# A change to a kernel

A Trainium2 kernel in raw Bass. Each change is traced through the code before it is run; then its result is given, and at the end why.

## The kernel

This version passes the check below. Parts that the changes do not touch are left out, as marked.

~~~python
from contextlib import ExitStack
import numpy as np
import concourse.bass as bass
from concourse import mybir
P = 128
F32 = mybir.dt.float32
BF16 = mybir.dt.bfloat16
ALU = mybir.AluOpType
ACT = mybir.ActivationFunctionType
AX = mybir.AxisListType
ds = bass.ds
BANK = 512
# ... lines 13 to 24 left out
def adaln_mamba_moe(nc, t, out, dbg=None):
    B, T, C = t["x"].shape
    KC = C // P
    DI = t["WinT"].shape[1] // 2
    ND = DI // P
    NS = t["A_log"].shape[1]
    DTR = t["WdtT"].shape[0]
    TAPS = t["conv_w"].shape[1]
    NT = T // P
    NTA = B * NT
    CH = T // BANK
    NE = t["smha_sim"].shape[1]
    HD = t["qkv"].shape[3]
    IM = t["w1"].shape[2]
    KI = IM // P
    QKV = 3 * HD
    SCALE = float(HD) ** -0.5
    TPC = BANK // P
    PARTS = 3
# ... lines 44 to 49 stand in the diff
        in_use = []
        def sem(name):
            in_use.append(nc.alloc_semaphore(name=name))
            return in_use[-1]
        def retire_semaphores():
            nc.clear_and_free_semaphores(list(in_use))
            in_use.clear()
            nc.all_engine_barrier()
        def sb(ctx, name, shape, dt=F32):
# ... lines 59 to 64 stand in the diff
        ident = sb(whole, "ident", [P, P])
        a_neg = sb(whole, "a_neg", [P, ND, NS])
        simn = sb(whole, "simn", [P, 2, KC, NE])
        sig = sb(whole, "sig", [P, 2, NE])
        chan = sb(whole, "chan", [P, ND, TAPS + 3])
        sel = sb(whole, "sel", [KB, GRP], BF16)
        root = sb(whole, "root", [P, len(LOG1P)])
        st = sb(whole, "st", [P, NTA * 6])
        mean = sb(whole, "mean", [P, NTA])
        rstd = sb(whole, "rstd", [P, NTA])
# ... lines 75 to 78 left out
        with ExitStack() as ph:
            c_col = sb(ph, "c_col", [P, B, KC])
            c_silu = sb(ph, "c_silu", [P, B, KC])
            c_bc = sb(ph, "c_bc", [P, B * KC, P])
# ... lines 83 to 87 left out
            gsign = sb(ph, "gsign", [P, B, C])
            gmag = sb(ph, "gmag", [P, B, C])
            ones = sb(ph, "ones", [P, P])
            a_exp = sb(ph, "a_exp", [P, ND, NS])
            ps_mod = psum(ph, "ps_mod", [P, 6, BANK])
            ps_sim = psum(ph, "ps_sim", [P, BANK])
            u_in, u_bc, u_small, u_root = sem("su_in"), sem("su_cbc"), sem("su_small"), sem("su_root")
            u_ident, u_dve, u_silu, u_mm, u_sim, u_act = (sem("su_ident"), sem("su_dve"), sem("su_silu"),
                                                          sem("su_mm"), sem("su_sim"), sem("su_act"))
            block = ph.enter_context(nc.Block())
            @block.sync
            def _(sp):
                for b in range(B):
                    for k in range(KC):
                        sp.dma_start(c_col[:, b, k:k + 1],
                                     t["c"][b, k * P:(k + 1) * P].unsqueeze(1)).then_inc(u_in, 16)
                sp.dma_start(wmod[:], t["wmod"].rearrange("(k p) n -> p k n", p=P)).then_inc(u_in, 16)
                for s, name in enumerate(("smha", "moe")):
                    sp.dma_start(sims[:, s], t[name + "_sim"].rearrange("(k p) e -> p k e", p=P)).then_inc(u_small, 16)
                    sp.dma_start(gates[:, s, :], t[name + "_gates"].partition_broadcast(P)).then_inc(u_small, 16)
                sp.dma_start(a_exp[:], t["A_log"].rearrange("(m p) n -> p m n", p=P)).then_inc(u_small, 16)
                for v, name in enumerate(("norm_w", "ln1_w", "ln1_b", "ln2_w", "ln2_b")):
                    sp.dma_start(vec[:, v, :], t[name].partition_broadcast(P)).then_inc(u_bc, 16)
                sp.dma_start(chan[:, :, 0:TAPS], t["conv_w"].rearrange("(m p) k -> p m k", p=P)).then_inc(u_bc, 16)
                for v, name in enumerate(("conv_b", "b_dt", "Dp")):
# ... lines 113 to 118 stand in the diff
                nc.gpsimd.memset(ident[:], 0.0).then_inc(u_ident, 1)
                nc.gpsimd.memset(sel[:], 0.0).then_inc(u_ident, 1)
                for i, (_, shift, _) in enumerate(LOG1P):
                    nc.gpsimd.memset(root[:, i:i + 1], shift).then_inc(u_root, 1)
                pool.wait_ge(u_ident, 2)
                nc.gpsimd.affine_select(out=ident[:], in_=ident[:], compare_op=ALU.not_equal, fill=1.0, base=0,
                                        pattern=[[-1, P]], channel_multiplier=1).then_inc(u_ident, 1)
                for k in range(PARTS):
                    pool.wait_ge(u_ident, 3 + k)
                    nc.gpsimd.affine_select(out=sel[:], in_=sel[:], compare_op=ALU.not_equal, fill=1.0,
                                            base=-k * GRP, pattern=[[-1, GRP]],
                                            channel_multiplier=1).then_inc(u_ident, 1)
            @block.scalar
            def _(act):
                act.wait_ge(u_in, 16 * (B * KC + 1))
                nc.scalar.activation(c_silu[:], c_col[:], ACT.Silu).then_inc(u_silu, 1)
                act.wait_ge(u_small, 16 * 5)
                nc.scalar.activation(sig[:], gates[:], ACT.Sigmoid).then_inc(u_act, 1)
                nc.scalar.activation(sims2[:], sims[:], ACT.Square).then_inc(u_act, 1)
                nc.scalar.activation(a_neg[:], a_exp[:], ACT.Exp).then_inc(u_act, 1)
                act.wait_ge(u_sim, 1)
                nc.scalar.activation(simr[:, 0], ps_sim[:, 0:2 * NE].rearrange("p (s e) -> p s e", s=2),
                                     ACT.Sqrt).then_inc(u_act, 1)
            @block.tensor
            def _(pe):
                pe.wait_ge(u_dve, 2)
                for b in range(B):
                    for n in range(3):
                        for k in range(KC):
                            last = nc.tensor.matmul(ps_mod[:, b * 3 + n, :], c_bc[:, b * KC + k, :],
                                                    wmod[:, k, n * BANK:(n + 1) * BANK],
                                                    start=(k == 0), stop=(k == KC - 1))
                last.then_inc(u_mm, 1)
                pe.wait_ge(u_act, 2)
                for s in range(2):
                    for k in range(KC):
                        last = nc.tensor.matmul(ps_sim[:, s * NE:(s + 1) * NE], ones[:], sims2[:, s, k, :],
                                                start=(k == 0), stop=(k == KC - 1))
                last.then_inc(u_sim, 1)
            @block.vector
            def _(dve):
                nc.vector.memset(ones[:], 1.0).then_inc(u_dve, 1)
                dve.wait_ge(u_silu, 1)
                nc.vector.tensor_copy(c_bc[:], c_silu[:].rearrange("p b k -> p (b k)").unsqueeze(2)
                                      .to_broadcast([P, B * KC, P])).then_inc(u_dve, 1)
                dve.wait_ge(u_mm, 1)
                nc.vector.tensor_copy(mod[:].rearrange("p b s c -> p (b s c)"),
# ... lines 166 to 172 left out
                for g in (GA, GB):
                    then(nc.vector.tensor_scalar(gsign[:], mod[:, :, g, :], 0.0, 2.0, ALU.is_ge, ALU.mult))
                    then(nc.vector.tensor_scalar_add(gsign[:], gsign[:], -1.0))
                    then(nc.vector.tensor_tensor(gmag[:], gsign[:], mod[:, :, g, :], ALU.mult))
                    then(nc.vector.scalar_tensor_tensor(out=mod[:, :, g, :], in0=gmag[:], scalar=0.25, in1=gsign[:],
                                                        op0=ALU.max, op1=ALU.mult))
                then(nc.vector.tensor_scalar_add(mod[:, :, CA, :], mod[:, :, CA, :], 1.0))
                then(nc.vector.tensor_scalar_add(mod[:, :, CB, :], mod[:, :, CB, :], 1.0))
                dve.wait_ge(u_act, 4)
                then(nc.vector.tensor_scalar_mul(a_neg[:], a_neg[:], -1.0))
                then(nc.vector.tensor_scalar_max(simr[:, 1], simr[:, 0], 1e-12))
                then(nc.vector.reciprocal(simr[:, 2], simr[:, 1]))
                then(nc.vector.tensor_tensor(simn[:], sims[:], simr[:, 2].unsqueeze(2).to_broadcast([P, 2, KC, NE]),
# ... lines 186 to 213 stand in the diff
                    nc.vector.tensor_tensor(diff[:, lo:hi], mean0, mean1, ALU.subtract).then_inc(s_mv, 1)
                    nc.vector.tensor_tensor(mean[:, lo:hi], mean0, mean1, ALU.add).then_inc(s_mv, 1)
                    nc.vector.tensor_tensor(std[:, lo:hi], cv0, cv1, ALU.add).then_inc(s_mv, 1)
                    dve.wait_ge(s_mv, 3)
                    nc.vector.scalar_tensor_tensor(out=diff[:, lo:hi], in0=diff[:, lo:hi], scalar=0.25,
                                                   in1=diff[:, lo:hi], op0=ALU.mult, op1=ALU.mult).then_inc(s_mv, 1)
                    nc.vector.tensor_scalar_mul(mean[:, lo:hi], mean[:, lo:hi], 0.5).then_inc(s_mv, 1)
                    nc.vector.tensor_scalar(std[:, lo:hi], std[:, lo:hi], 1.0 / C, EPS_LN,
                                            ALU.mult, ALU.add).then_inc(s_mv, 1)
                    dve.wait_ge(s_mv, 6)
                    nc.vector.tensor_tensor(std[:, lo:hi], std[:, lo:hi], diff[:, lo:hi], ALU.add).then_inc(s_ve, 1)
                    dve.wait_ge(s_sd, 1)
                    nc.vector.reciprocal(rstd[:, lo:hi], std[:, lo:hi]).then_inc(s_rs, 1)
                @block.scalar
                def _(act):
                    act.wait_ge(s_ve, 1)
                    nc.scalar.activation(std[:, lo:hi], std[:, lo:hi], ACT.Sqrt).then_inc(s_sd, 1)
        def modulated_norm(tag, src, dst, lo, dst_lo, b, shift, gain, ssq_too):
            with ExitStack() as ph:
                junk = [sb(ph, f"{tag}_junk{p}", [P, C]) for p in range(2)]
                s_c, s_h, s_q = (sem(f"{tag}_{n}") for n in ("centred", "h", "sq"))
# ... lines 235 to 249 stand in the diff
                        act.sem_inc(s_q, 2)
                        with act.Fori(0, NT - 1, 2) as i:
                            for p in range(2):
                                act.wait_ge(s_h, i + p + 1)
                                act.wait_ge(s_q, i + p + 1)
                                nc.scalar.activation(junk[p][:], tile(dst, i + p + dst_lo), ACT.Square,
                                                     accum_out=ssq[:, ds(i + lo + p, 1)]).then_inc(s_q, 1)
# ... lines 257 to 292 stand in the diff
                                nc.vector.scalar_tensor_tensor(out=nb[p][:], in0=tile(src, i + p + src_lo),
                                                               scalar=rnorm[:, ds(i + lo + p, 1)], in1=w,
                                                               op0=ALU.mult, op1=ALU.mult).then_inc(s_nb, 1)
# ... lines 296 to 348 stand in the diff
                        srows = slice((glo - lo + src_lo) * C, (glo - lo + src_lo + NT) * C)
                        if k:
                            pool.wait_ge(s_g, 2 * k)
                        nc.gpsimd.tensor_tensor(gsrc[:].rearrange("p (t c) -> p t c", c=C),
                                                src[:, srows].rearrange("p (t c) -> p t c", c=C),
                                                g.unsqueeze(1).to_broadcast([P, NT, C]), ALU.mult).then_inc(s_g, 1)
                        pool.wait_ge(s_g, 2 * k + 1)
                        nc.gpsimd.tensor_tensor(resid[:, rows], resid[:, rows], gsrc[:], ALU.add).then_inc(s_g, 1)
        def gating(tag, psl):
            which = 0 if tag == "n1" else 1
            with ExitStack() as ph:
# ... lines 360 to 366 left out
                s_d, s_a, s_x, s_r = sem(tag + "_gd"), sem(tag + "_ga"), sem(tag + "_gx"), sem(tag + "_rank")
# ... lines 368 to 372 left out
                def _(pool):
                    for e in range(NE):
                        nc.gpsimd.memset(rank[:, e:e + 1], float(NE - e)).then_inc(s_r, 1)
                @block.scalar
                def _(act):
                    nc.scalar.activation(red[:, 0, :], ssq[:], ACT.Sqrt).then_inc(s_a, 1)
                    act.wait_ge(s_x, 1)
                    nc.scalar.activation(l2[:], l2[:], ACT.Exp).then_inc(s_a, 1)
                @block.vector
                def _(dve):
# ... lines 383 to 390 left out
                    then(nc.vector.tensor_tensor(lg[:], psl[:, 0:NTA * NE].rearrange("p (t e) -> p t e", e=NE),
                                                 rnorm[:].unsqueeze(2).to_broadcast([P, NTA, NE]), ALU.mult))
                    then(nc.vector.tensor_tensor(lg[:], lg[:], sig[:, which, :].unsqueeze(1)
                                                 .to_broadcast([P, NTA, NE]), ALU.subtract))
                    dve.wait_ge(s_r, NE)
                    for k in range(2):
# ... lines 397 to 399 left out
                        then(nc.vector.tensor_tensor(key[:], one[:], rank[:].unsqueeze(1)
                                                     .to_broadcast([P, NTA, NE]), ALU.mult))
                        then(nc.vector.tensor_reduce(red[:, 3, :], key[:], AX.X, ALU.max))
                        then(nc.vector.tensor_tensor(one[:] if k else mask[:], key[:], per_token(3), ALU.is_equal))
                        if k == 0:
                            then(nc.vector.scalar_tensor_tensor(out=l2[:], in0=mask[:], scalar=-1e4, in1=lg[:],
                                                                op0=ALU.mult, op1=ALU.add))
                    then(nc.vector.tensor_tensor(mask[:], mask[:], one[:], ALU.add))
                    then(nc.vector.tensor_scalar(red[:, 4, :], red[:, 1, :], 0.0, None, ALU.is_le))
                    then(nc.vector.tensor_tensor(mask[:], mask[:], per_token(4), ALU.mult))
# ... lines 410 to 412 left out
                    then(nc.vector.tensor_scalar_max(red[:, 5, :], red[:, 1, :], 0.0))
                    nc.vector.tensor_tensor(l2[:], lg[:], per_token(5), ALU.subtract).then_inc(s_x, 1)
                    dve.wait_ge(s_a, 2)
                    then(nc.vector.tensor_tensor(l2[:], l2[:], mask[:], ALU.mult))
                    then(nc.vector.tensor_reduce(red[:, 3, :], l2[:], AX.X, ALU.add))
                    then(nc.vector.reciprocal(red[:, 4, :], red[:, 3, :]))
                    then(nc.vector.tensor_tensor(out_w, l2[:], per_token(4), ALU.mult))
# ... lines 420 to 426 stand in the diff
                    h = sb(ph, f"h{b}", [P, NT * C])
                    modulated_norm(f"m{b}", resid, h, lo, 0, b, SA, CA, True)
                    transposed(f"t{b}", NT, lo, h, 0, xnT, 0, vec[:, 0, :], None, "rms",
                               gate=[(mod[:, b, GA, :], lo)])
                u = sb(seq, f"u{b}", [P, ND, T])
                XW = T + TAPS
                xd = sb(seq, f"xd{b}", [P, ND, XW])
                parts = sb(seq, f"parts{b}", [KB, 2 * NG, T], BF16)
                with ExitStack() as ph:
# ... lines 436 to 448 left out
                    ps = psum(ph, f"psx{b}", [P, 2 * CH, BANK])
                    (s_w, s_mm, s_xm, s_zero, s_cv, s_u, s_dt, s_bc, s_dtc, s_sp, s_rep, s_x, s_ab, s_ex, s_rl, s_sq,
                     s_d) = (sem(f"c{b}_{n}") for n in
                             ("w", "mm", "xm", "zero", "cv", "u", "dt", "bc", "dtc", "sp", "rep", "x", "ab", "ex",
# ... lines 453 to 455 left out
                        at = 2 * (v % CH)
                        return m, ps[:, at:at + 2, :], xd[:, m, hf * UW:(hf + 1) * UW]
                    def two(buf):
                        return buf.rearrange("p (c n) -> p c n", c=2)
                    block = ph.enter_context(nc.Block())
                    @block.sync
                    def _(sp):
                        sp.dma_start(win[:], t["WinT"][:, 0:DI].rearrange("(k p) n -> p k n", p=P)).then_inc(s_w, 16)
                        sp.dma_start(wx[:], t["WxT"].rearrange("(k p) n -> p k n", p=P)).then_inc(s_w, 16)
                        sp.dma_start(wdt[:], t["WdtT"]).then_inc(s_w, 16)
                        sp.wait_ge(s_sp, 4 * CH)
                        for k in range(PARTS):
                            for g in range(2 * NG):
                                sp.dma_start(parts[k * GRP:(k + 1) * GRP, g, :],
                                             split[g * GRP:(g + 1) * GRP, k, :]).then_inc(s_rep, 16)
                        sp.wait_ge(s_rep, 16 * PARTS * 2 * NG)
                    @block.tensor
                    def _(pe):
                        pe.wait_ge(s_w, 16 * 3)
                        for m in range(ND):
                            for c in range(CH):
# ... lines 477 to 479 left out
                                for k in range(KC):
                                    last = nc.tensor.matmul(ps[:, step % (2 * CH), :], win[:, k, m * P:(m + 1) * P],
                                                            xnT[:, k, c * BANK:(c + 1) * BANK],
                                                            start=(k == 0), stop=(k == KC - 1))
                                last.then_inc(s_mm, 1)
                        for m in range(ND):
# ... lines 486 to 488 left out
                            for c in range(CH):
                                last = nc.tensor.matmul(ps[0:DTR, c, :], wx[:, m, 0:DTR],
                                                        u[:, m, c * BANK:(c + 1) * BANK],
                                                        start=(m == 0), stop=(m == ND - 1))
                                if m == ND - 1:
                                    last.then_inc(s_dt, 1)
                            for c in range(CH):
                                last = nc.tensor.matmul(ps[0:2 * NS, CH + c, :], wx[:, m, DTR:DTR + 2 * NS],
                                                        u[:, m, c * BANK:(c + 1) * BANK],
                                                        start=(m == 0), stop=(m == ND - 1))
                                if m == ND - 1:
                                    last.then_inc(s_bc, 1)
                        pe.wait_ge(s_dtc, CH)
                        for v in range(NV):
# ... lines 503 to 505 left out
                            for j in range(2):
# ... lines 507 to 510 left out
                                last = nc.tensor.matmul(x[:, j, :], wdt[:, m * P:(m + 1) * P],
                                                        dt[:, c * BANK:(c + 1) * BANK], start=True, stop=True)
                            last.then_inc(s_x, 1)
                    @block.scalar
                    def _(act):
# ... lines 516 to 519 left out
                        for m in range(ND):
                            for c in range(CH):
                                act.wait_ge(s_mm, m * CH + c + 1)
                                nc.scalar.activation(xd[:, m, c * BANK + TAPS - 1:(c + 1) * BANK + TAPS - 1],
                                                     ps[:, (m * CH + c) % (2 * CH), :], ACT.Copy).then_inc(s_xm, 1)
# ... lines 525 to 527 left out
                        for c in range(CH):
                            act.wait_ge(s_dt, c + 1)
                            nc.scalar.activation(dt[:, c * BANK:(c + 1) * BANK], ps[0:DTR, c, :],
                                                 ACT.Copy).then_inc(s_dtc, 1)
                        for v in range(NV):
# ... lines 533 to 535 left out
                            if v >= 2:
                                act.wait_ge(s_d, (v - 2) * (NQ + 1) + 1)
                                act.wait_ge(s_sq, (v - 1) * NQ)
# ... lines 539 to 543 left out
                            for i in range(NQ):
                                k = v * NQ + i
                                if k >= 3:
                                    act.wait_ge(s_d, (k - 3) // NQ * (NQ + 1) + (k - 3) % NQ + 1)
                                    act.wait_ge(s_sq, k - 2)
                                nc.scalar.activation(square[k % 3][:], e[:], ACT.Square, bias=root[:, i:i + 1],
                                                     scale=LOG1P[i][0]).then_inc(s_sq, 1)
                    @block.vector
                    def _(dve):
                        nc.vector.memset(xd[:, :, 0:TAPS - 1], 0.0).then_inc(s_zero, 1)
                        dve.wait_ge(s_zero, 1)
                        for m in range(ND):
                            dve.wait_ge(s_xm, (m + 1) * CH)
                            nc.vector.tensor_scalar(u[:, m, :], xd[:, m, 0:T], chan[:, m, 0:1], None,
                                                    ALU.mult).then_inc(s_cv, 1)
                            for k in range(1, TAPS):
                                dve.wait_ge(s_cv, TAPS * m + k)
                                nc.vector.scalar_tensor_tensor(out=u[:, m, :], in0=xd[:, m, k:k + T],
                                                               scalar=chan[:, m, k:k + 1], in1=u[:, m, :],
                                                               op0=ALU.mult, op1=ALU.add).then_inc(s_cv, 1)
                        for c in range(CH):
# ... lines 565 to 569 left out
                            nc.vector.tensor_tensor(rest[:], values, split[:, 0, cols], ALU.subtract).then_inc(s_sp, 1)
# ... lines 571 to 573 left out
                            nc.vector.tensor_tensor(split[:, 2, cols], rest[:], split[:, 1, cols],
                                                    ALU.subtract).then_inc(s_sp, 1)
                        for v in range(NV):
# ... lines 577 to 579 left out
                            nc.vector.tensor_scalar(two(delta), x, chan[:, m, TAPS + 1:TAPS + 2], 0.0,
                                                    ALU.add, ALU.max).then_inc(s_rl, 1)
                            dve.wait_ge(s_ex, v + 1)
                            for i in range(NQ):
                                dve.wait_ge(s_sq, v * NQ + i + 1)
                                if v or i:
                                    dve.wait_ge(s_d, done + i)
                                nc.vector.scalar_tensor_tensor(out=poly[:], in0=square[(v * NQ + i) % 3][:],
                                                               scalar=LOG1P[i][2], in1=poly[:] if i else ex[v % 2][:],
                                                               op0=ALU.add, op1=ALU.mult).then_inc(s_d, 1)
# ... lines 590 to 592 left out
                with ExitStack() as ph:
                    HB = 2
# ... lines 595 to 610 left out
                    def _(pe):
# ... lines 612 to 620 left out
                        def accumulate(c, n, q, f, first=False, final=False):
                            pe.wait_ge(s_hc, (c * NS + n) * NU + 2 * NU + f + 1)
                            for j in range(HB):
                                last = nc.tensor.matmul(ps_y[:, f * HB + j, :], ident[:], hc[q][f][:, j, :],
# ... lines 625 to 682 left out
                    def _(pool):
                        pool.sem_inc(s_acc, 2 * NU)
                        with pool.Fori(0, CH) as c:
                            with pool.Fori(0, NS - 1, 2) as n:
                                for q in range(2):
                                    k = c * NS + n + q
                                    for f in range(NU):
                                        pool.wait_ge(s_scan, k * ND + ND + (f + 1) * HB)
                                        pool.wait_ge(s_cc, k + 2)
                                        pool.wait_ge(s_acc, k * NU + f + 1)
                                        nc.gpsimd.tensor_tensor(hc[q][f][:], hst[q][f][:],
                                                                cbc[q][:].unsqueeze(1).to_broadcast([P, HB, BANK]),
                                                                ALU.mult).then_inc(s_hc, 1)
# ... lines 696 to 733 left out
                with ExitStack() as ph:
# ... lines 735 to 745 left out
                    def _(sp):
                        sp.dma_start(wz[:], t["WinT"][:, DI:2 * DI].rearrange("(k p) n -> p k n", p=P)).then_inc(s_w, 16)
                        sp.dma_start(wo[:], t["WoutT"].rearrange("(m p) n -> p m n", p=P)).then_inc(s_w, 16)
                    @block.tensor
                    def _(pe):
                        pe.wait_ge(s_w, 32)
                        with pe.Fori(0, CH) as c:
                            for m in range(ND):
                                pe.wait_ge(s_zs, c * ND + m + 1)
                                for k in range(KC):
                                    last = nc.tensor.matmul(psz[:, m, :], wz[:, k, m * P:(m + 1) * P],
# ... lines 757 to 760 left out
                            for i in range(TPC):
                                if i % TPB == 0:
                                    pe.wait_ge(s_x, c * NB + i // TPB + 1)
                                for m in range(ND):
                                    last = nc.tensor.matmul(pso[:, i, :], yg[:, m, i * P:(i + 1) * P], wo[:, m, :],
# ... lines 766 to 769 left out
                    def _(act):
                        act.sem_inc(s_zs, ND)
                        act.sem_inc(s_yg, ND)
                        with act.Fori(0, CH) as c:
                            for m in range(ND):
                                act.wait_ge(s_z, c * ND + m + 1)
                                act.wait_ge(s_yg, c * ND + m + 1)
                                nc.scalar.activation(zs[:, m, :], psz[:, m, :], ACT.Silu).then_inc(s_zs, 1)
# ... lines 778 to 796 left out
                    def _(pool):
                        with pool.Fori(0, CH) as c:
                            for n in range(NB):
                                pool.wait_ge(s_x, c * NB + n + 1 + NB)
                                rows = resid[:, ds(c * (TPC * C) + (lo + n * TPB) * C, TPB * C)]
                                nc.gpsimd.tensor_tensor(rows, rows, og[:, n * TPB:(n + 1) * TPB, :]
                                                        .rearrange("p t c -> p (t c)"), ALU.add).then_inc(s_r, 1)
            retire_semaphores()
        with ExitStack() as ffn:
# ... lines 806 to 810 left out
            with ExitStack() as att:
# ... lines 812 to 814 left out
                with ExitStack() as pro:
# ... lines 816 to 820 left out
                    with ExitStack() as ph:
# ... lines 822 to 824 left out
                        RING = 4
                        psq = psum(ph, "psq", [P, RING, BANK])
                        pst = [psum(ph, f"q_pst{p}", [P, 2, P]) for p in range(2)]
# ... lines 828 to 830 left out
                        def _(sp):
                            for k in range(KC):
                                for s in range(3):
                                    src = t["qkv"][:, k * P:(k + 1) * P, s, :].rearrange("e p h -> p e h")
                                    sp.dma_start(wq[:, k, :, s * HD:(s + 1) * HD], src).then_inc(s_w, 16)
                        @block.gpsimd
                        def _(pool):
                            pool.sem_inc(s_q, 2 * NE)
                            with pool.Fori(0, NTA - 1, 2) as i:
                                for p in range(2):
                                    pool.wait_ge(s_q, (i + p) * NE + NE)
                                    nc.gpsimd.tensor_copy(nTb[p][:], n1T[:, :, ds((i + p) * P, P)]).then_inc(s_n, 1)
                        @block.tensor
                        def _(pe):
                            def transposes(i, p):
                                pe.wait_ge(s_comb, i * NE + NE + RING)
                                pe.wait_ge(s_a, i + 1)
                                for s in range(2):
                                    last = nc.tensor.transpose(pst[p][:, s, :], acc[p][:, s * HD:(s + 1) * HD],
                                                               ident[:])
                                last.then_inc(s_t, 1)
                            def project(i, p, first=False):
                                pe.wait_ge(s_n, i + 1)
                                for e in range(NE):
                                    pe.wait_ge(s_comb, i * NE + e + 1)
                                    for k in range(KC):
                                        last = nc.tensor.matmul(psq[:, e % RING, 0:QKV], nTb[p][:, k, :],
# ... lines 858 to 888 left out
                        def _(act):
                            act.sem_inc(s_a, 2)
                            with act.Fori(0, NTA - 1, 2) as i:
                                for p in range(2):
                                    act.wait_ge(s_t, i + p + 3)
                                    for s, dst in enumerate((qT, kT)):
                                        nc.scalar.activation(tile(dst, i + p, P), pst[p][:, s, :], ACT.Copy)
                                    nc.scalar.activation(tile(va, i + p, HD), acc[p][:, 2 * HD:QKV],
                                                         ACT.Copy).then_inc(s_a, 1)
                attn = sb(att, "attn", [P, NTA * HD])
                with ExitStack() as ph:
# ... lines 900 to 908 left out
                    pst = [psum(ph, f"a_pst{x}", [P, TPC, P]) for x in range(2)]
# ... lines 910 to 912 left out
                    s_c = [sem(f"a_c{x}") for x in range(2)]
# ... lines 914 to 924 left out
                    def _(pool):
                        nc.gpsimd.memset(cmask[:], 0.0).then_inc(s_mask, 1)
                        pool.wait_ge(s_mask, 1)
                        nc.gpsimd.affine_select(out=cmask[:], in_=cmask[:], compare_op=ALU.is_ge, fill=NEG, base=0,
                                                pattern=[[-1, P]], channel_multiplier=1).then_inc(s_mask, 1)
                        pool.sem_inc(s_s, 2)
                        with pool.Fori(0, NTA - 1, 2) as i:
                            for p in range(2):
                                pool.wait_ge(s_s, i + p + 1)
                                nc.gpsimd.tensor_copy(qs[p][:], tile(qT, i + p, P)).then_inc(s_qs, 1)
                    @block.tensor
                    def _(pe):
                        def scores(b, r):
                            pe.wait_ge(s_qs, b * NT + (r + 1))
                            pe.wait_ge(s_e, b * NT + (r + 1))
                            for c in range(0, (r + 1) * P, BANK):
                                w = min(BANK, (r + 1) * P - c)
                                last = nc.tensor.matmul(pss[:, c:c + w], qs[r % 2][:], kT[:, ds(b * T + c, w)],
                                                        start=True, stop=True)
                            last.then_inc(s_s, 1)
                        def outputs(b, r):
                            pe.wait_ge(s_e, b * NT + (r + 2))
                            for c, (s0, s1) in enumerate(groups[r]):
                                x = (base[r] + c) % 2
                                pe.wait_ge(s_c[x], b * (base[NT] // 2) + ((base[r] + c) // 2 + 1))
                                for s in range(s0, s1):
                                    last = nc.tensor.transpose(pst[x][:, s - s0, :], pb[r % 2][:, s * P:(s + 1) * P],
# ... lines 952 to 957 left out
                            for s in range(r + 1):
                                last = nc.tensor.matmul(pso[r % 2][:, 0:HD], pT[r % 2][:, s, :],
# ... lines 960 to 1020 left out
                with ExitStack() as ph:
# ... lines 1022 to 1027 left out
                    pst = [psum(ph, f"o_pst{p}", [P, BANK]) for p in range(2)]
                    s_w, s_a, s_t, s_c, s_m, s_d = (sem("po_" + n) for n in ("w", "a", "t", "c", "m", "d"))
                    block = ph.enter_context(nc.Block())
                    @block.sync
                    def _(sp):
                        sp.dma_start(wp[:].rearrange("p (e c) -> p e c", c=C),
                                     t["o_proj"].rearrange("e h c -> h e c")).then_inc(s_w, 16)
                    @block.gpsimd
                    def _(pool):
                        pool.sem_inc(s_t, 2)
                        with pool.Fori(0, NTA - 1, 2) as i:
                            for p in range(2):
                                pool.wait_ge(s_t, i + p + 1)
                                nc.gpsimd.tensor_copy(ab[p][:], tile(attn, i + p, HD)).then_inc(s_a, 1)
# ... lines 1042 to 1057 left out
                    def _(act):
                        act.sem_inc(s_c, 2)
                        act.sem_inc(s_m, 2 * NP)
                        with act.Fori(0, NTA - 1, 2) as i:
                            for p in range(2):
                                act.wait_ge(s_t, i + p + 3)
                                act.wait_ge(s_m, i * NP + 2 * NP)
                                nc.scalar.activation(aT[p][:], pst[p][:, 0:P], ACT.Copy).then_inc(s_c, 1)
                    @block.vector
                    def _(dve):
                        dve.sem_inc(s_d, 4 * PER)
                        with dve.Fori(0, NTA - 1, 2) as i:
                            for e in range(NE):
                                n, off = divmod(e * C, BANK)
                                for p in range(2):
                                    dve.wait_ge(s_m, i * NP + (2 * n + p + 1 + 2 * NP))
                                    dve.wait_ge(s_d, i * NE + (2 * e + p - 1 + 4 * PER))
                                    nc.vector.scalar_tensor_tensor(
                                        out=tile(hs, i + p), in0=psp[:, n % 2, p, off:off + C],
                                        scalar=rw[:, 0, ds((i + p) * NE + e, 1)], in1=tile(hs, i + p),
                                        op0=ALU.mult, op1=ALU.add).then_inc(s_d, 1)
# ... lines 1079 to 1085 left out
            with ExitStack() as ph:
# ... lines 1087 to 1096 left out
                def _(sp):
                    for k in range(KC):
                        sp.dma_start(w1[:, k], t["w1"][:, k * P:(k + 1) * P, :]
                                     .rearrange("e p i -> p e i")).then_inc(s_w, 16)
                    for k in range(KI):
                        sp.dma_start(w2[:, k], t["w2"][:, k * P:(k + 1) * P, :]
                                     .rearrange("e p c -> p e c")).then_inc(s_w, 16)
                    with sp.Fori(0, B * CH) as c:
                        sp.wait_ge(s_r, c + 1)
                        sp.dma_start(out_rows[:, ds(c * TPC, TPC), :],
                                     resid[:, ds(c * (TPC * C), TPC * C)]
                                     .rearrange("p (t c) -> p t c", c=C)).then_inc(s_out, 16)
                    sp.wait_ge(s_out, 16 * B * CH)
                @block.tensor
                def _(pe):
                    def up(c, e):
                        for m in range(KI):
                            pe.wait_ge(s_g, (c * NE + e) * KI + m + 1)
                            for k in range(KC):
                                last = nc.tensor.matmul(psg[:, e % 2, m, :], w1[:, k, e, m * P:(m + 1) * P],
# ... lines 1117 to 1119 left out
                    def down(c, e):
                        pe.wait_ge(s_g, (c * NE + e) * KI + 3 * KI)
                        for i in range(TPC):
                            if i % TPB == 0:
                                pe.wait_ge(s_cb, (c * NE + e) * TPC + i + TPB)
                            for m in range(KI):
                                last = nc.tensor.matmul(psm[:, e % 2, i, :], inter[e % 2][:, m, i * P:(i + 1) * P],
# ... lines 1127 to 1136 left out
                def _(act):
                    act.sem_inc(s_g, 2 * KI)
                    act.sem_inc(s_dn, 2 * TPC)
                    with act.Fori(0, B * CH) as c:
                        for e in range(NE):
                            act.wait_ge(s_dn, (c * NE + e) * TPC + TPC)
                            for m in range(KI):
                                act.wait_ge(s_up, (c * NE + e) * KI + m + 1)
                                nc.scalar.activation(inter[e % 2][:, m, :], psg[:, e % 2, m, :],
                                                     ACT.Gelu).then_inc(s_g, 1)
                @block.vector
                def _(dve):
                    dve.sem_inc(s_cb, 2 * TPC)
                    for b in range(B):
                        with dve.Fori(b * CH, (b + 1) * CH) as c:
# ... lines 1152 to 1164 left out
                            rows = hs[:, ds(c * (TPC * C), TPC * C)].rearrange("p (t c) -> p t c", c=C)
# ... lines 1166 to 1168 left out
                def _(pool):
                    with pool.Fori(0, B * CH) as c:
                        pool.wait_ge(s_f, c + 1)
                        cols = ds(c * (TPC * C), TPC * C)
                        nc.gpsimd.tensor_tensor(resid[:, cols], resid[:, cols], hs[:, cols], ALU.add).then_inc(s_r, 1)
# ... lines 1174 to 1199 left out
~~~

## The check

Each version is built for the chip and then run in the instruction-level simulator with its race detector on. The run must end, and the outputs must be finite and agree with the reference within bounds. A version can fail by a data race, a semaphore race, a deadlock, NaN or inf, wrong values, a read of memory that it has not written, or a refusal by the build. The simulator fills memory that was never written with NaN and refuses most reads of bytes that still belong to an earlier tile. The race detector takes semaphore waits and drains, with what follows from them, as order. Queue order serves between TensorE's matmuls and transposes, except in the row-tile case below; on another engine it does not order a compute instruction's write after an earlier compute instruction's read, whatever the distance. It also counts as data races, when nothing orders them, two engines on one PSUM bank and 32-partition quadrant, reads included; two matmuls from different row tiles of one tiling mode into one bank and quadrant; and two Pool instructions in which different Q7 cores both read or both write the same 16 partitions, the cores being counted from each operand's start partition. A wait on an engine's compute instruction covers its earlier compute instructions. Most reads of SBUF or PSUM bytes last written under another tensor's name are refused, padding included.

## Change 1, to the kernel above

~~~diff
--- before.py
+++ after.py
@@ -44,6 +44,7 @@
     GRP = 32
     NG = NS // GRP
     KB = PARTS * GRP
+    GR = 4
     TPB = BANK // C
     NB = TPC // TPB
     with ExitStack() as whole:
@@ -59,6 +60,7 @@
             return ctx.enter_context(nc.sbuf_tensor(name, shape, dt))
         def psum(ctx, name, shape, dt=F32):
             return ctx.enter_context(nc.psum_tensor(name, shape, dt))
+        x_loaded = [sem(f"x_loaded{b}") for b in range(B)]
         resid = sb(whole, "resid", [P, NTA * C])
         mod = sb(whole, "mod", [P, B, 6, C])
         vec = sb(whole, "vec", [P, 5, C])
@@ -113,6 +115,10 @@
                     for m in range(ND):
                         sp.dma_start(chan[:, m, TAPS + v:TAPS + v + 1],
                                      t[name][m * P:(m + 1) * P].unsqueeze(1)).then_inc(u_bc, 16)
+                rows = t["x"].rearrange("b (t p) c -> p (b t) c", p=P)
+                for i in range(0, NTA, GR):
+                    sp.dma_start(resid[:, i * C:(i + GR) * C].rearrange("p (t c) -> p t c", c=C),
+                                 rows[:, i:i + GR, :]).then_inc(x_loaded[i // NT], 16)
                 sp.wait_ge(u_bc, 16 * (6 + 3 * ND))
             @block.gpsimd
             def _(pool):
@@ -186,28 +192,20 @@
                                              ALU.mult))
         def tile(buf, i, width=C):
             return buf[:, ds(i * width, width)]
-        def norm_stats(tag, src, lo, hi):
+        def norm_stats(tag, src, lo, hi, load=False):
             with ExitStack() as ph:
                 std = sb(ph, tag + "_std", [P, NTA])
                 diff = sb(ph, tag + "_diff", [P, NTA])
-                s_load, s_st, s_mv, s_ve, s_sd, s_rs = (sem(f"{tag}_{n}") for n in ("load", "st", "mv", "ve", "sd", "rs"))
-                load = tag.startswith("x")
+                s_st, s_mv, s_ve, s_sd, s_rs = (sem(f"{tag}_{n}") for n in ("st", "mv", "ve", "sd", "rs"))
                 n = hi - lo
                 block = ph.enter_context(nc.Block())
-                if load:
-                    @block.sync
-                    def _(sp):
-                        for q in range(4):
-                            a, z = lo + q * n // 4, lo + (q + 1) * n // 4
-                            rows = t["x"].rearrange("b (t p) c -> p (b t) c", p=P)
-                            sp.dma_start(src[:, a * C:z * C].rearrange("p (t c) -> p t c", c=C),
-                                         rows[:, a:z, :]).then_inc(s_load, 16)
                 @block.vector
                 def _(dve):
                     if load:
-                        dve.wait_ge(s_load, 16 * 4)
-                    with dve.Fori(lo, hi) as i:
-                        nc.vector.bn_stats(tile(st, i, 6), tile(src, i)).then_inc(s_st, 1)
+                        dve.wait_ge(x_loaded[lo // NT], 16 * (NT // GR))
+                    with dve.Fori(lo, hi - GR + 1, GR) as i:
+                        for p in range(GR):
+                            nc.vector.bn_stats(tile(st, i + p, 6), tile(src, i + p)).then_inc(s_st, 1)
                     dve.wait_ge(s_st, n)
                     _, mean0, cv0, _, mean1, cv1 = (st[:].rearrange("p (t s) -> p s t", s=6)[:, v, lo:hi]
                                                     for v in range(6))
@@ -235,15 +233,17 @@
                 block = ph.enter_context(nc.Block())
                 @block.vector
                 def _(dve):
-                    with dve.Fori(0, NT) as i:
-                        nc.vector.scalar_tensor_tensor(out=tile(dst, i + dst_lo), in0=tile(src, i + lo),
-                                                       scalar=mean[:, ds(i + lo, 1)], in1=mod[:, b, gain, :],
-                                                       op0=ALU.subtract, op1=ALU.mult).then_inc(s_c, 1)
-                    dve.wait_ge(s_c, NT)
-                    with dve.Fori(0, NT) as i:
-                        nc.vector.scalar_tensor_tensor(out=tile(dst, i + dst_lo), in0=tile(dst, i + dst_lo),
-                                                       scalar=rstd[:, ds(i + lo, 1)], in1=mod[:, b, shift, :],
-                                                       op0=ALU.mult, op1=ALU.add).then_inc(s_h, 1)
+                    with dve.Fori(0, NT - GR + 1, GR) as i:
+                        for p in range(GR):
+                            nc.vector.scalar_tensor_tensor(out=tile(dst, i + p + dst_lo), in0=tile(src, i + p + lo),
+                                                           scalar=mean[:, ds(i + p + lo, 1)], in1=mod[:, b, gain, :],
+                                                           op0=ALU.subtract, op1=ALU.mult).then_inc(s_c, 1)
+                        for p in range(GR):
+                            if p == 0:
+                                dve.wait_ge(s_c, i + GR)
+                            nc.vector.scalar_tensor_tensor(out=tile(dst, i + p + dst_lo), in0=tile(dst, i + p + dst_lo),
+                                                           scalar=rstd[:, ds(i + p + lo, 1)], in1=mod[:, b, shift, :],
+                                                           op0=ALU.mult, op1=ALU.add).then_inc(s_h, 1)
                 if ssq_too:
                     @block.scalar
                     def _(act):
@@ -257,36 +257,41 @@
         def transposed(tag, n, lo, src, src_lo, dstT, dst_cols, w, b, mode, gate, psl=None):
             with ExitStack() as ph:
                 ln = mode == "ln"
-                nb = [sb(ph, f"{tag}_nb{p}", [P, C]) for p in range(2)]
-                nT = [sb(ph, f"{tag}_nT{p}", [P, KC, P]) for p in range(2)]
-                tmp = sb(ph, tag + "_tmp", [P, NTA * C]) if ln else None
-                junk = [sb(ph, f"{tag}_junk{p}", [P, C]) for p in range(2)]
+                nb = [sb(ph, f"{tag}_nb{p}", [P, C]) for p in range(GR)]
+                nT = [sb(ph, f"{tag}_nT{p}", [P, KC, P]) for p in range(GR)]
+                cen = [sb(ph, f"{tag}_cen{p}", [P, C]) for p in range(GR)]
+                junk = [sb(ph, f"{tag}_junk{p}", [P, C]) for p in range(GR)]
                 gsrc = sb(ph, tag + "_gsrc", [P, NT * C]) if gate else None
-                pst = [psum(ph, f"{tag}_pst{p}", [P, KC, P]) for p in range(2)]
+                pst = [psum(ph, f"{tag}_pst{p}", [P, BANK]) for p in range(GR)]
                 (s_ms, s_sd, s_rn, s_c, s_nb, s_tr, s_cp, s_lg, s_st, s_sq, s_g) = (
                     sem(f"{tag}_{x}") for x in ("ms", "sd", "rn", "cen", "nb", "tr", "cp", "lg", "st", "sq", "gate"))
                 block = ph.enter_context(nc.Block())
+                def turned(p):
+                    return pst[p][:, 0:KC * P].rearrange("p (k n) -> p k n", k=KC)
                 @block.vector
                 def _(dve):
-                    dve.sem_inc(s_tr, 2)
-                    if ln:
-                        with dve.Fori(0, n) as i:
-                            nc.vector.scalar_tensor_tensor(out=tile(tmp, i), in0=tile(src, i + src_lo),
-                                                           scalar=mean[:, ds(i + lo, 1)], in1=w,
-                                                           op0=ALU.subtract, op1=ALU.mult).then_inc(s_c, 1)
-                        dve.wait_ge(s_c, n)
-                    else:
+                    dve.sem_inc(s_tr, GR)
+                    if not ln:
                         nc.vector.tensor_scalar(rnorm[:, lo:lo + n], ssq[:, lo:lo + n], 1.0 / C, EPS_RMS,
                                                 ALU.mult, ALU.add).then_inc(s_ms, 1)
                         dve.wait_ge(s_sd, 1)
                         nc.vector.reciprocal(rnorm[:, lo:lo + n], rnorm[:, lo:lo + n]).then_inc(s_rn, 1)
                         dve.wait_ge(s_rn, 1)
-                    with dve.Fori(0, n - 1, 2) as i:
-                        for p in range(2):
+                    else:
+                        dve.sem_inc(s_nb, GR)
+                    with dve.Fori(0, n - GR + 1, GR) as i:
+                        if ln:
+                            for p in range(GR):
+                                dve.wait_ge(s_nb, i + p + 1)
+                                nc.vector.scalar_tensor_tensor(out=cen[p][:], in0=tile(src, i + p + src_lo),
+                                                               scalar=mean[:, ds(i + p + lo, 1)], in1=w,
+                                                               op0=ALU.subtract, op1=ALU.mult).then_inc(s_c, 1)
+                        for p in range(GR):
                             dve.wait_ge(s_tr, i + p + 1)
                             if ln:
                                 dve.wait_ge(s_sq, i + p + 1)
-                                nc.vector.scalar_tensor_tensor(out=nb[p][:], in0=tile(tmp, i + p),
+                                dve.wait_ge(s_c, i + p + 1)
+                                nc.vector.scalar_tensor_tensor(out=nb[p][:], in0=cen[p][:],
                                                                scalar=rstd[:, ds(i + lo + p, 1)], in1=b,
                                                                op0=ALU.mult, op1=ALU.add).then_inc(s_nb, 1)
                             else:
@@ -296,53 +301,54 @@
                 @block.tensor
                 def _(pe):
                     def logits(i, p):
+                        pe.wait_ge(s_cp, i + p + 1 + GR)
                         for k in range(KC):
                             last = nc.tensor.matmul(psl[:, ds((i + p) * NE, NE)], nT[p][:, k, :],
                                                     simn[:, 0 if tag == "n1" else 1, k, :],
                                                     start=(k == 0), stop=(k == KC - 1))
                         last.then_inc(s_lg, 1)
-                    with pe.Fori(0, n - 1, 2) as i:
-                        for p in range(2):
-                            pe.wait_ge(s_nb, i + p + 1)
+                    with pe.Fori(0, n - GR + 1, GR) as i:
+                        for p in range(GR):
+                            pe.wait_ge(s_nb, i + p + 1 + (GR if ln else 0))
                             pe.wait_ge(s_cp, i + p + 1)
                             for k in range(KC):
-                                last = nc.tensor.transpose(pst[p][:, k, :], nb[p][:, k * P:(k + 1) * P], ident[:])
+                                last = nc.tensor.transpose(turned(p)[:, k, :], nb[p][:, k * P:(k + 1) * P], ident[:])
                             last.then_inc(s_tr, 1)
+                            if ln and p:
+                                logits(i, p - 1)
                         if ln:
-                            for p in range(2):
-                                pe.wait_ge(s_cp, i + p + 3)
-                                logits(i, p)
+                            logits(i, GR - 1)
                 @block.scalar
                 def _(act):
-                    act.sem_inc(s_cp, 2)
+                    act.sem_inc(s_cp, GR)
                     if not ln:
                         act.wait_ge(s_ms, 1)
                         nc.scalar.activation(rnorm[:, lo:lo + n], rnorm[:, lo:lo + n], ACT.Sqrt).then_inc(s_sd, 1)
                     else:
-                        act.sem_inc(s_sq, 2)
-                        act.sem_inc(s_lg, 2)
-                        act.sem_inc(s_st, 2)
-                    with act.Fori(0, n - 1, 2) as i:
-                        for p in range(2):
+                        act.sem_inc(s_sq, GR)
+                        act.sem_inc(s_lg, GR)
+                        act.sem_inc(s_st, GR)
+                    with act.Fori(0, n - GR + 1, GR) as i:
+                        for p in range(GR):
                             if ln:
-                                act.wait_ge(s_nb, i + p + 1)
+                                act.wait_ge(s_nb, i + p + 1 + GR)
                                 act.wait_ge(s_sq, i + p + 1)
                                 nc.scalar.activation(junk[p][:], nb[p][:], ACT.Square,
                                                      accum_out=ssq[:, ds(i + lo + p, 1)]).then_inc(s_sq, 1)
-                            act.wait_ge(s_tr, i + p + 3)
+                            act.wait_ge(s_tr, i + p + 1 + GR)
                             if ln:
                                 act.wait_ge(s_lg, i + p + 1)
                                 act.wait_ge(s_st, i + p + 1)
-                                nc.scalar.activation(nT[p][:], pst[p][:], ACT.Copy).then_inc(s_cp, 1)
+                                nc.scalar.activation(nT[p][:], turned(p), ACT.Copy).then_inc(s_cp, 1)
                             else:
-                                nc.scalar.activation(dstT[:, :, ds((i + p) * P + dst_cols, P)], pst[p][:],
+                                nc.scalar.activation(dstT[:, :, ds((i + p) * P + dst_cols, P)], turned(p),
                                                      ACT.Copy).then_inc(s_cp, 1)
                 @block.gpsimd
                 def _(pool):
                     if ln:
-                        with pool.Fori(0, n - 1, 2) as i:
-                            for p in range(2):
-                                pool.wait_ge(s_cp, i + p + 3)
+                        with pool.Fori(0, n - GR + 1, GR) as i:
+                            for p in range(GR):
+                                pool.wait_ge(s_cp, i + p + 1 + GR)
                                 nc.gpsimd.tensor_copy(dstT[:, :, ds((i + p) * P, P)], nT[p][:]).then_inc(s_st, 1)
                     for k, (g, glo) in enumerate(gate):
                         rows = slice(glo * C, (glo + NT) * C)
@@ -420,7 +426,7 @@
         for b in range(B):
             lo = b * NT
             tag = f"s{b}"
-            norm_stats(f"x{b}", resid, lo, lo + NT)
+            norm_stats(f"x{b}", resid, lo, lo + NT, load=True)
             with ExitStack() as seq:
                 xnT = sb(seq, f"xnT{b}", [P, KC, T])
                 with ExitStack() as ph:
~~~

### Trace

1. The diff, hunk by hunk.
 - `GR = 4` is a new constant.
 - `x_loaded` is one semaphore per batch, made by `sem()` right after `psum` is defined.
 - The setup block's sync queue gains loads of all of `resid`, GR tiles per DMA, on `x_loaded[i // NT]`.
 - `norm_stats` loses its sync block and `s_load`. It gains a `load` flag, a wait on `x_loaded[lo // NT]` and a loop of step GR.
 - `modulated_norm` fuses two loops into one with groups of four.
 - `transposed` goes from 2 to GR buffers (`nb`, `nT`, `junk`, and `pst` as whole banks), replaces `tmp` by `cen`, pre-increments `s_nb`, and interleaves `logits`.
 - The call site passes `load=True` for the x stats.

2. Sizes. `TPB = BANK // C` and the `mod` shape, with `ps_mod` at `[P, 6, BANK]` indexed by `b * 3 + n`, give B = 2. Three banks per batch hold 6C values, so C = 256, KC = 2. T is a multiple of 512, so NT is a multiple of 4 and GR divides NT and NTA. No group of four straddles two batches. T is not printed; take NT = 8 as an example: i = 0, 4 go to `x_loaded[0]` and i = 8, 12 to `x_loaded[1]`, each reaching 32. The wait asks for `16 * (NT // GR)` = 32, the full count, so partial DMA counts cannot satisfy it.

3. Load contents. `resid[:, i*C:(i+GR)*C]` takes `rows[:, i:i+GR, :]`, the same mapping as the removed block. `resid` is in `whole`, allocated before the setup block, and no printed setup line touches it. Partition is dim 0 and the last dim is contiguous. For batch 0 the wait on the DVE precedes `bn_stats`, and later readers follow the stats block.

4. `norm_stats` loop: `Fori(lo, hi - GR + 1, GR)`. For lo = 0, hi = 8 it covers i = 0 and 4, eight `bn_stats`, each incrementing `s_st`; `wait_ge(s_st, n)` needs 8. For the second batch it is i = 8, 12, again eight. The counts agree.

5. `modulated_norm`: at i = 0, four centring ops bring `s_c` to 4, and `wait_ge(s_c, i + GR)` asks 4. At i = 4 it asks 8 after eight increments; the last trip, i = NT - 4, asks NT. The wait at p == 0 covers p = 1..3, since all four are counted. `s_h` still rises once per tile, so the ACT wait `i + p + 1` has its tile. The fused loop writes distinct tiles, and ACT reads a tile only after its final write.

6. `transposed`, ln mode, `cen` reuse. `s_nb` starts at 4. At i = 0, p = 0 the wait is for 1 and passes. At i = 4, p = 0 it wants 5, which is 4 plus the completion of the first nb op, the last reader of `cen[0]`. Then `wait_ge(s_c, i + p + 1)` orders the read of `cen[p]` after its write. The `nb[p]` overwrite at i = 4, p = 0 wants `s_tr` 5 (first transpose done) and `s_sq` 5 (first Square done). PE and ACT readers wait `i + p + 1 + GR` on `s_nb`, matching the pre-increment. In rms mode no pre-increment is made, and PE adds 0.

7. Can interleaved `logits` deadlock? PE order at i = 0 is transpose 0, transpose 1, logits 0 (`s_cp` >= 5), transpose 2, logits 1, transpose 3, logits 2, logits 3. ACT copy 0 wants `s_tr` 5, `s_lg` 1 and `s_st` 1, the latter two being pre-incremented to 4. `s_tr` 5 is met by transpose 0. At i = 4, copy 4 wants `s_lg` 5 (logits 0 done) and `s_st` 5 (Pool copy 0 done, which needs only `s_cp` 5). No cycle.

8. PSUM: four `pst` tensors of one bank each plus at most `psl`, which is one bank by its gating slice. Each `pst` bank is written by PE and then read by ACT under `s_tr`, and rewritten under `s_cp`. `turned(p)` spans 256 fp32, inside the bank. Logits groups are closed (`stop`) before the next opens on `psl`, so `first_mm` clearing bits there loses no partial sum. SBUF grows by about 10 KiB for the small buffers while `tmp` goes; the total cannot be formed from the printed lines.

9. Semaphore lifetime. Does `x_loaded[1]` survive to its wait? `sem` does `in_use.append(...)`, so both `x_loaded` handles stand in `in_use`. `retire_semaphores` does `nc.clear_and_free_semaphores(list(in_use))` and then a barrier. Its printed call stands at twelve spaces, after the phases in `seq` and before `with ExitStack() as ffn`, which is the body of `for b in range(B)`. It therefore runs at the end of b = 0. Before the change each x load had its own semaphore, made inside `norm_stats` after the previous retire; that pairing is gone.

10. Follow b = 0, then b = 1. The DMAs of batch 1 were issued in setup and raise `x_loaded[1]` to its full count during the long first batch. Nothing waits on it in b = 0, as `lo // NT` = 0. The retire clears it to 0 and frees it. In b = 1, `norm_stats("x1", ..., load=True)` runs `dve.wait_ge(x_loaded[1], 16 * (NT // GR))` on the old handle. No DMA is issued for that semaphore again.

11. Could a reused number rescue the wait? New semaphores of `x1` may take the freed number. Their increments come from DVE instructions behind this wait, or from ACT behind `s_ve`, which the same DVE queue raises. The DVE is stuck, so no such increment occurs and the block's end is never reached. The wait stands for ever whichever number is reused.

12. A second fault may sit in the same place: no engine waited on the DMA increments of `x_loaded[1]` before the clear. A detector might name this as a semaphore race at the clear. The wait itself is ordered after the clear by the barrier. That reading is possible rather than certain.

13. Weighing. The regrouped loops and counts close. The prefetch semaphore of batch 1 is wiped by the retire at the end of batch 0, and the DVE then waits for a count that nobody will supply. With the DMAs landed before the clear, as their early issue makes all but sure, the hang follows. A semaphore race at the clear is the rival. The forecast is a deadlock at the start of the second batch's statistics.

Verdict before the run: it deadlocks (chance of passing: 4 in 100).

### Result

The version deadlocked.

~~~text
DeadlockException: Deadlock detected!
simulate(): machine quiescent with 6 timeline(s) still parked — deadlock:
  The program has branches, so an instruction said to be still to come may never run.
  Core 0: DVE is stuck at I-2294 (RegisterMove): x_loaded1 (Sem101) is 0 and must be >= 64. Everything found on this core that adds to it has run; SP I-87 (DMACopy, kernel.py:120) is the last in program order.
  Core 0: PE is stuck at I-2379 (EventSemaphore): barrier_Pool_Activation_PE_DVE_SP_release (Sem97) is 0 and must be >= 1. PL I-2386 (EventSemaphore) would add 4, but comes 1 instruction after I-2385, where PL is stuck; 19 more instructions would add to it.
  Core 0: SP is stuck at I-2383 (EventSemaphore): barrier_Pool_Activation_PE_DVE_SP_release (Sem97) is 0 and must be >= 1. PL I-2386 (EventSemaphore) would add 4, but comes 1 instruction after I-2385, where PL is stuck; 19 more instructions would add to it.
  Core 0: PL is stuck at I-2385 (EventSemaphore): barrier_Pool_Activation_PE_DVE_SP_gather (Sem96) is 2 and must be >= 4. SP I-2546 (Drain) would add 1, but comes 1 instruction after I-2383, where SP is stuck; 77 more instructions would add to it.
  Core 0: ACT is stuck at I-2373 (Activation, kernel.py:228): x1_ve (Sem102) is 0 and must be >= 1. DVE I-2367 (TensorTensor, kernel.py:222) would add 1, but comes 22 instructions after I-2294, where DVE is stuck.
~~~

## Trying a fix

Steps 9 to 11 found it: `x_loaded1` (Sem101) is 0 and must be >= 64 because the retire of batch 0 cleared it, and SP I-87, its last DMA, had run. The handle has to stay out of `in_use` until its own batch has waited for the load.

~~~diff
--- before.py
+++ after.py
@@ -61,5 +61,5 @@
         def psum(ctx, name, shape, dt=F32):
             return ctx.enter_context(nc.psum_tensor(name, shape, dt))
-        x_loaded = [sem(f"x_loaded{b}") for b in range(B)]
+        x_loaded = [nc.alloc_semaphore(name=f"x_loaded{b}") for b in range(B)]
         resid = sb(whole, "resid", [P, NTA * C])
         mod = sb(whole, "mod", [P, B, 6, C])
@@ -428,4 +428,5 @@
             tag = f"s{b}"
             norm_stats(f"x{b}", resid, lo, lo + NT, load=True)
+            in_use.append(x_loaded[b])
             with ExitStack() as seq:
                 xnT = sb(seq, f"xnT{b}", [P, KC, T])
~~~

The retire of batch 0 now clears `x_loaded[0]` only, after its full count was waited for. `x_loaded[1]` keeps its 64, so the second wait passes, and it is cleared only at the end of batch 1. One more semaphore stays live across the retire, a small cost. A fault in the regrouped loops or in the second half, which was never reached, could still show, but their printed counts close. Chance of passing: 86 in 100.

The patched version passed the check.

The run confirms that the second batch's wait now passes and that nothing behind it in the regrouped code fails the check; it was not run on a chip. The patch cures the fault and gives up no part of the prefetch. It rests on `in_use.append(x_loaded[b])` standing in the batch's own trip, after the retire of the trip before, so that the wait comes before the first clear that includes the handle. The append is plain Python at build time: put just before the `norm_stats` call of the same trip it would serve as well, so the handle need not stay out of `in_use` until the wait, as the forecast had it. The forecast's "clears `x_loaded[0]` only" holds between the two load semaphores: `list(in_use)` also holds those that `sem()` registered.

## Why change 1 failed

The rule is in the code: a count that is cleared, with no increment still to come, never rises again. Before the change each x load had its own `s_load`, issued and waited on inside one `norm_stats` call, so no clear fell between the load and its wait.

A chip would be harmed, since the Trainium skill's page on debugging hangs lists unsatisfiable semaphore waits as a cause; not run there.

The trace in hindsight. The forecast before the first run was right, and for the real cause. Step 9 decided it, by following both handles into `in_use` and on to the clear; step 10 carried them to the second trip's wait.

Step 2 took NT = 8 openly as an example; the message's 64 gives NT = 16, with four loads per batch.

The result settles step 11: no reused number rescued the wait. Step 12's second fault, a clear unordered with the DMA increments of `x_loaded[1]`, did not show: the clear ran with the race detector on, and no semaphore race was reported. In the patched version the DVE waits for each full count before the first clear that includes that semaphore.

Step 8 left the SBUF total open because lines are left out; this version reached the simulator, so space did not stop it.

To carry over. When loads are hoisted out of a loop whose end clears every registered semaphore, check for each hoisted semaphore that its full count is waited on before the first clear that includes it, and that no later wait on it counts on increments made before that clear.
